# A change to a kernel

A Trainium2 kernel in raw Bass. Each change is traced through the code before it is run; then its result is given, and at the end why.

## The inputs

From the reference program:

~~~python
kernel_name = 'mk_flamingo_gated_d4_seqx_r8_6b99dd'
~~~

The reference program's inputs, by name, type and shape:

~~~text
x: float32 [8, 256, 128]
ctx_1024: float32 [8, 512, 128]
itok_BxS_8_8191: int32 [8, 256]
itok_BxS2_1_8191: int32 [8, 512]
mask_BxSxS2_if1: int32 [8, 256, 512]
mask_SxS2_bk0: bool [256, 512]
mask_BxS2_bk1: bool [8, 512]
g_xattn: float32 [4]
g_ffn: float32 [4]
L0_xattn_Wq: float32 [128, 128]
L0_xattn_bq: float32 [128]
L0_xattn_Wk: float32 [128, 128]
L0_xattn_bk: float32 [128]
L0_xattn_Wv: float32 [128, 128]
L0_xattn_bv: float32 [128]
L0_xattn_Wo: float32 [128, 128]
L0_xattn_bo: float32 [128]
L0_ffn_Wg: float32 [128, 8]
L0_ffn_W1: float32 [8, 128, 512]
L0_ffn_b1: float32 [8, 512]
L0_ffn_W2: float32 [8, 512, 128]
L0_ffn_b2: float32 [8, 128]
L1_xattn_w_query: float32 [128, 16, 64]
L1_xattn_b_query: float32 [16, 1, 64]
L1_xattn_w_value: float32 [128, 16, 64]
L1_xattn_b_value: float32 [16, 1, 64]
L1_xattn_w_key: float32 [128, 16, 64]
L1_xattn_b_key: float32 [16, 1, 64]
L1_xattn_w_projection: float32 [16, 128, 64]
L1_xattn_b_projection: float32 [1, 128]
L1_ffn_rhs: float32 [128, 128]
L2_xattn_W_q: float32 [128, 128]
L2_xattn_W_k: float32 [128, 128]
L2_xattn_W_v: float32 [128, 128]
L2_xattn_W_o: float32 [128, 128]
L2_ffn_router_W: float32 [128, 15]
L2_ffn_router_b: float32 [15]
L2_ffn_sW1: float32 [128, 128]
L2_ffn_sb1: float32 [128]
L2_ffn_sW2: float32 [128, 128]
L2_ffn_sb2: float32 [128]
L2_ffn_eW1: float32 [15, 128, 128]
L2_ffn_eb1: float32 [15, 128]
L2_ffn_eW2: float32 [15, 128, 128]
L2_ffn_eb2: float32 [15, 128]
L3_xattn_Wq: float32 [128, 128]
L3_xattn_bq: float32 [128]
L3_xattn_Wk: float32 [128, 128]
L3_xattn_bk: float32 [128]
L3_xattn_Wv: float32 [128, 128]
L3_xattn_bv: float32 [128]
L3_xattn_Wo: float32 [128, 128]
L3_xattn_bo: float32 [128]
L3_ffn_weight: float32 [128, 128]
L3_ffn_bias: float32 [128]
~~~

## The kernel

This version passes the check below. Parts that the changes do not touch are left out, as marked.

~~~python
from contextlib import ExitStack
import numpy as np
import concourse.bass as bass
from concourse import mybir
P = 128
B, S, S2, D = 8, 256, 512, 128
NTILE = B * S // P
QT = S // P
KT = S2 // P
CHUNK = 512
NCHUNK = B * S // CHUNK
HEADS = 16
# ... lines 13 to 22 left out
class Phase:
    used = []
    def __init__(self, nc, name):
        self.nc, self.name, self.stack = nc, name, ExitStack()
# ... lines 27 to 31 left out
    def sb(self, name, shape, dt=F32):
        return self.stack.enter_context(self.nc.sbuf_tensor(f"{self.name}_{name}", shape, dt))
    def ps(self, name, shape, dt=F32):
        return self.stack.enter_context(self.nc.psum_tensor(f"{self.name}_{name}", shape, dt))
    def sem(self, name):
        handle = self.nc.alloc_semaphore(f"{self.name}_{name}")
        Phase.used.append(handle)
        return handle
    @staticmethod
    def clear_used(nc):
        nc.clear_and_free_semaphores(Phase.used)
        nc.all_engine_barrier()
        Phase.used.clear()
    def block(self):
        return self.nc.Block(no_gpsimd_drain=True)
# ... lines 47 to 52 stand in the diff
        ones_done, cast_done = ph.sem("ones_done"), ph.sem("cast_done")
        raw_gates = ph.sb("raw_gates", [P, 8])
        res.qkv_in, res.ctx_in = ph.sem("qkv_in"), [ph.sem(f"ctx_in{i}") for i in range(CTX_LOADS)]
# ... lines 56 to 58 left out
        with ph.block() as block:
            @block.sync
            def _(sp):
                sp.dma_start(res.b_raw[:], io["b_rows"].unsqueeze(0)).then_inc(bias_in, 16)
# ... lines 63 to 68 left out
                for i in range(CTX_LOADS):
                    n = NTILE // CTX_LOADS
                    sp.dma_start(res.ctxT[:, n * i:n * i + n], io["ctxT"].rearrange("d (t n c) -> d t n c", n=P, c=2)[:, n * i:n * i + n]).then_inc(res.ctx_in[i], 16)
# ... lines 72 to 92 left out
            def _(dve):
                dve.memset(res.ones[:], 1.0).then_inc(ones_done, 1)
                dve.memset(res.onesb[:], 1.0).then_inc(ones_done, 1)
                dve.wait_ge(loaded, 16)
                dve.tensor_copy(res.identb[:], res.ident[:]).then_inc(cast_done, 1)
                dve.wait_ge(cast_done, 1)
                dve.wait_ge(ones_done, 2)
                for c in range(NCHUNK):
# ... lines 101 to 106 stand in the diff
        dve.bn_stats(res.stats[:, tile, :].rearrange("p o s -> p (o s)"), res.X[:, tile, :].rearrange("p o d -> p (o d)")).then_inc(stats_done, 1)
    dve.wait_ge(stats_done, base + n)
# ... lines 109 to 111 left out
def norm_phase(nc, io, res, name, transposed=True, router=None):
    with Phase(nc, name) as ph:
        std = ph.sb("std", [P, NTILE])
        r0 = ph.sb("r0", [P, NTILE])
        rr = ph.sb("rr", [P, NTILE])
# ... lines 117 to 122 stand in the diff
            @block.vector
            def _(dve):
# ... lines 125 to 151 left out
            def _(act):
                act.wait_ge(var_done, 1)
                act.activation(std[:], var_eps[:], ACT.Sqrt).then_inc(std_done, 1)
                if transposed:
                    for c in range(NCHUNK):
                        act.wait_ge(turned, c + 1)
                        act.copy(res.xnT[:, c * CHUNK:(c + 1) * CHUNK], psT[c % 2][:]).then_inc(copied, 1)
# ... lines 159 to 161 left out
                if router:
                    router.sync(sp)
# ... lines 164 to 169 stand in the diff
                        pe.wait_ge(xn_done, 3 * c + 3)
                        pe.wait_ge(xn_pool, c + 1)
# ... lines 172 to 180 left out
def store_phase(nc, io, res):
    with Phase(nc, "store") as ph:
        stored = ph.sem("stored")
        with ph.block() as block:
            @block.sync
            def _(sp):
                sp.dma_start(io["out"].rearrange("(t p) d -> p t d", p=P), res.X[:]).then_inc(stored, 16)
                sp.wait_ge(stored, 16)
# ... lines 189 to 191 left out
def layer0_attention(nc, io, res):
    scale = 1.0 / float(np.sqrt(L0_E))
    with Phase(nc, "a0") as ph:
        O = ph.sb("O", [P, NTILE, D])
        attend_layer0(nc, io, res, ph, O, scale)
        with Phase(nc, "a0o") as po:
            project_out(nc, io, res, po, O, "L0_WoT", "L0_bo", res.gates[:, 0:1], res.queue)
def attend_layer0(nc, io, res, outer, O, scale):
    n_chunks = B * S2 // CHUNK
    ctxT = res.ctxT
    LEAD = 4
    wide_scale = 1.0 / float(np.sqrt(WIDE_E))
# ... lines 204 to 210 stand in the diff
        m0 = [ph.sb(f"m0_{i}", full) for i in range(2)]
        sc = [ph.sb(f"sc_{i}", full) for i in range(2)]
# ... lines 213 to 217 left out
        osum = ph.sb("osum", [P, 2, rows])
# ... lines 219 to 225 stand in the diff
        minus_i = ph.sb("minus_i", [P, P], BF16)
        psF = ph.ps("psF", [P, 6 * rows])
        psS = ph.ps("psS", [P, 2 * rows])
        psV = ph.ps("psV", [P, 2 * rows])
        psP = [ph.ps(f"psP{i}", [P, CHUNK]) for i in range(2)]
        psK = ph.ps("psK", [P, CHUNK])
        m1 = ph.ps("m1", full)
        rec = m1[:, 0].rearrange("p h s -> p (h s)")[:, 0:rows]
        psR = psK[0:1, 0:D]
        qkv_made, qkv_out = ph.sem("qkv_made"), ph.sem("qkv_out")
# ... lines 236 to 248 stand in the diff
            return v.rearrange("p (o s h) -> p o h s", o=1, h=L0_HEADS).to_broadcast(full)
# ... lines 250 to 257 left out
        with ph.block() as block:
# ... lines 259 to 285 left out
            def _(sp):
                sp.dma_start(res.wq1[:], io["L1_wq"]).then_inc(w_in, 16)
                sp.dma_start(w1k[:], io["L1_wk"]).then_inc(w_in, 16)
                sp.dma_start(w1v[:], io["L1_wv"]).then_inc(w_in, 16)
# ... lines 290 to 297 left out
                with sp.Fori(0, n_chunks) as n:
                    one = bass.ds(n, 1)
                    for g in range(W_PAIRS // 2):
                        sp.wait_ge(wide_out, n_wide * n + 2 * g + 2)
                        sp.dma_start(res.wide_k[one, :, 2 * g:2 * g + 2].rearrange("o p a k -> (o p) a k"), k_stage[g][:]).then_inc(wk_stored[g], 16)
                    for l in range(2):
                        sp.wait_ge(k_cut[l], 3 * n + 3)
                        for part in range(3):
# ... lines 306 to 312 stand in the diff
            def _(pe):
                def wide(n, i):
                    m = n * n_wide + i
                    if m >= 2:
                        pe.wait_ge(wide_out, m - 1)
                    keys = ctxT[:, 2 * n:2 * n + 2].rearrange("d t n c -> d (t n c)")
                    if i < W_PAIRS:
                        pe.matmul(psP[m % 2][:], w1k[:, i * P:(i + 1) * P], keys, start=True, stop=True).then_inc(wide_made, 1)
                    else:
                        k, c = (i - W_PAIRS) // VC, (i - W_PAIRS) % VC
                        pe.matmul(psP[m % 2][:], keys[:, k * P:(k + 1) * P], w1v[:, c * CHUNK:(c + 1) * CHUNK], start=True, stop=True).then_inc(wide_made, 1)
                def keys_made(n, l):
# ... lines 325 to 328 left out
                    keys = ctxT[:, 2 * n:2 * n + 2].rearrange("d t n c -> d (t n c)")
# ... lines 330 to 411 left out
            def _(act):
# ... lines 413 to 415 left out
                def copy_qkv(t):
                    act.wait_ge(qkv_made, t + 1)
                    act.copy(first_of(t), psF[:]).then_inc(qkv_out, 1)
                def cut(n, l, part, first):
# ... lines 420 to 422 left out
                    act.copy(parts[l][:, part, :], psK[:]).then_inc(k_cut[l], 1)
                def wide_keys(n, g, first):
                    if not first:
                        act.wait_ge(wk_stored[g], 16 * n)
                    for p in range(2 * g, 2 * g + 2):
                        act.wait_ge(wide_made, n * n_wide + p + 1)
                        act.activation(k_stage[g][:, p % 2, :], psP[p % 2][:], ACT.Identity, bias=b1k[:, p:p + 1]).then_inc(wide_out, 1)
                def wide_values(n, k, first):
                    if not first:
                        act.wait_ge(wv_stored[k], 16 * n)
                    for c in range(VC):
                        i = W_PAIRS + k * VC + c
                        act.wait_ge(wide_made, n * n_wide + i + 1)
                        act.copy(v_stage[k][:, c * CHUNK:(c + 1) * CHUNK], psP[i % 2][:]).then_inc(wide_out, 1)
# ... lines 437 to 440 left out
                act.copy(res.bias_row1[:], psR).then_inc(row_out, 1)
                act.activation(res.q_bias[:], b1q[:], ACT.Identity, scale=wide_scale).then_inc(bias_out, 1)
                def pair(i, ahead, first=False):
# ... lines 444 to 454 left out
                    cut(i, 1, 2, first)
# ... lines 456 to 462 stand in the diff
                    pair(i, True)
# ... lines 464 to 468 left out
            def _(dve):
# ... lines 470 to 483 left out
                def back(t, b, first=False):
# ... lines 485 to 487 left out
                    dve.tensor_tensor(pv1[:], ex[b][:], spread_kv(psV[:]), ALU.mult).then_inc(pv1_done, 1)
# ... lines 489 to 496 left out
                    dve.tensor_tensor(O[:, bass.ds(t, 1), :].rearrange("p o (r e) -> p (o r) e", e=L0_E),
                                      osum[:].rearrange("p e r -> p r e"),
                                      rec.unsqueeze(2).to_broadcast([P, rows, L0_E]), ALU.mult).then_inc(norm_done, 1)
# ... lines 500 to 508 left out
def project_out(nc, io, res, ph, O, wo_name, bo_name, gate, constants):
    wo = ph.sb("wo", [P, D])
    bo = ph.sb("bo", [P, D])
    OT = [ph.sb(f"OT{i}", [P, CHUNK]) for i in range(2)]
    psT = [ph.ps(f"psT{i}", [P, CHUNK]) for i in range(2)]
# ... lines 514 to 529 stand in the diff
                if c >= 2:
                    pe.wait_ge(copied, c - 1)
# ... lines 532 to 536 left out
            for c in range(NCHUNK):
# ... lines 538 to 542 left out
                for k in range(4):
                    y = psY[c % 2][:, k * P:(k + 1) * P]
# ... lines 545 to 548 left out
        def _(act):
            for c in range(NCHUNK):
                act.wait_ge(turned, c + 1)
                if c >= 2:
                    act.wait_ge(projected, c - 1)
# ... lines 554 to 559 stand in the diff
                x = res.X[:, 4 * c:4 * c + 4, :].rearrange("p t d -> p (t d)")
                dve.scalar_tensor_tensor(x, psY[c % 2][:], gate, x, ALU.mult, ALU.add).then_inc(added, 1)
# ... lines 562 to 564 left out
L0_EXPERTS, L0_HIDDEN, L0_CAPACITY = 8, 512, 256
ROW_HALVES = L0_CAPACITY // P
class QueueConstants:
    def __init__(self, ph):
        self.wg, self.iota = ph.sb("wg", [P, L0_EXPERTS]), ph.sb("iota", [P, L0_EXPERTS])
        self.tri_f, self.tri = ph.sb("tri_f", [P, P]), ph.sb("tri", [P, P], BF16)
        self.lane, self.tile_no = ph.sb("lane", [P, 1]), ph.sb("tile_no", [P, NTILE])
        self.place_f, self.place = ph.sb("place_f", [P, L0_CAPACITY]), ph.sb("place", [P, L0_CAPACITY], BF16)
    def sync(self, sp, io, sem):
        sp.dma_start(self.wg[:], io["L0_Wg"]).then_inc(sem, 16)
        sp.dma_start(self.iota[:], io["c_iota"][0:L0_EXPERTS].partition_broadcast(P)).then_inc(sem, 16)
        sp.dma_start(self.tri_f[:], io["c_tri"]).then_inc(sem, 16)
        sp.dma_start(self.lane[:], io["c_lane"].unsqueeze(1)).then_inc(sem, 16)
        sp.dma_start(self.tile_no[:], io["c_iota"].partition_broadcast(P)).then_inc(sem, 16)
        sp.dma_start(self.place_f[:], io["c_place"].partition_broadcast(P)).then_inc(sem, 16)
        sp.wait_ge(sem, 96)
class Router:
    def __init__(self, ph, io, res, E, top_k, w_name, b_name, constants=None):
        self.constants = constants
        self.io, self.res, self.E, self.top_k, self.w_name, self.b_name = io, res, E, top_k, w_name, b_name
        self.wide = [P, NTILE, E]
        if constants:
            self.wg, self.iota = constants.wg, constants.iota
        else:
            self.wg, self.bg, self.iota = ph.sb("wg", [P, E]), ph.sb("bg", [P, E]), ph.sb("iota", [P, E])
        self.prob = ph.sb("prob", [P, NTILE, E])
        self.top, self.den, self.rec = ph.sb("top", [P, NTILE]), ph.sb("den", [P, NTILE]), ph.sb("rec", [P, NTILE])
        self.val, self.idx, self.idxf = ph.sb("val", [P, NTILE, 8]), ph.sb("idx", [P, NTILE, 8], U32), ph.sb("idxf", [P, NTILE, 8])
        self.onehot = ph.sb("onehot", [P, top_k, NTILE, E])
        self.psL = ph.ps("psL", [P, NTILE, E])
        self.w_in, self.logits, self.biased, self.topped, self.shifted, self.exped, self.summed, self.inverted, self.normed = (
            ph.sem(n) for n in ("router_in", "logits", "biased", "topped", "shifted", "exped", "summed", "inverted", "normed"))
        self.sorted_, self.indexed, self.floated, self.hot = (ph.sem(n) for n in ("sorted", "indexed", "floated", "hot"))
# ... lines 598 to 603 left out
    def sync(self, sp):
        io, E, w_name, b_name = self.io, self.E, self.w_name, self.b_name
        if self.constants:
            return
        sp.dma_start(self.wg[:], io[w_name]).then_inc(self.w_in, 16)
        sp.dma_start(self.iota[:], io["c_iota"][0:E].partition_broadcast(P)).then_inc(self.w_in, 16)
        if b_name:
            sp.dma_start(self.bg[:], io[b_name].partition_broadcast(P)).then_inc(self.w_in, 16)
    def scalar(self, act):
        act.wait_ge(self.shifted, 1)
        act.activation(self.prob[:], self.prob[:], ACT.Exp).then_inc(self.exped, 1)
    def vector(self, dve):
# ... lines 616 to 619 left out
        if b_name:
            dve.tensor_tensor(self.prob[:], self.psL[:], self.bg[:].unsqueeze(1).to_broadcast(wide), ALU.add).then_inc(self.biased, 1)
# ... lines 622 to 626 left out
        dve.tensor_tensor(self.prob[:], self.prob[:], self.top[:].unsqueeze(2).to_broadcast(wide), ALU.subtract).then_inc(self.shifted, 1)
# ... lines 628 to 632 left out
        dve.tensor_tensor(self.prob[:], self.prob[:], self.rec[:].unsqueeze(2).to_broadcast(wide), ALU.mult).then_inc(self.normed, 1)
# ... lines 634 to 641 left out
        dve.wait_ge(self.floated, 1)
        for k in range(top_k):
# ... lines 644 to 654 stand in the diff
        with Phase(nc, "f0r") as ph:
            router = Router(ph, io, res, E, 2, "L0_Wg", None, res.queue)
            norm_phase(nc, io, res, "n1", router=router)
            queue_up(nc, io, res, ph, router, xn_dram, y_dram, weight, token, target)
        queued_experts(nc, io, res, xn_dram, y_dram, weight, token, target)
def queue_up(nc, io, res, ph, router, xn_dram, y_dram, weight, token, target):
    E, capacity = L0_EXPERTS, L0_CAPACITY
# ... lines 662 to 668 stand in the diff
    psC = [ph.ps(f"psC{k}", wide) for k in range(2)]
    psT = ph.ps("psT", [P, E])
    psTab = ph.ps("psTab", [3 * E, capacity])
    psI = ph.ps("psI", [P, ROW_HALVES, 3 * E])
# ... lines 673 to 675 left out
    parts = ph.sb("parts", [P, 2, NTILE, 3, E], BF16)
    hot = ph.sb("hot", [P, 2, NTILE, capacity], BF16)
# ... lines 678 to 705 stand in the diff
            last.then_inc(counted, 1)
            for k in range(2):
                pe.matmul(psC[k][:], queue.tri[:], chose[:, k], start=True, stop=False, skip_group_check=True)
                for t in range(NTILE - 1):
                    last = pe.matmul(psC[k][:, t + 1:, :], res.onesb[:], chose[:, k, t:t + 1, :].to_broadcast([P, NTILE - 1 - t, E]),
# ... lines 711 to 720 left out
            for half in range(ROW_HALVES):
                last = pe.transpose(psI[:, half, :], table[:, half * P:(half + 1) * P], res.ident[0:3 * E, 0:3 * E])
# ... lines 723 to 729 stand in the diff
                    pool.tensor_scalar(row_no[:, half, e:e + 1], queue.lane[:], float(2 * N_TOKENS + e * capacity + half * P + 2 * P), None,
# ... lines 731 to 733 left out
            for k in range(2):
                pool.tensor_tensor(parts[:, k, :, 0, :], onehot[:, k], tile_one[:].unsqueeze(2).to_broadcast(wide), ALU.mult).then_inc(parts_made, 1)
                pool.tensor_tensor(parts[:, k, :, 1, :], onehot[:, k], queue.lane[:].unsqueeze(2).to_broadcast(wide), ALU.mult).then_inc(parts_made, 1)
                pool.tensor_scalar(parts[:, k, :, 2, :], onehot[:, k], float(k), None, ALU.mult).then_inc(parts_made, 1)
        @block.vector
        def _(dve):
# ... lines 740 to 752 left out
            for k in range(2):
# ... lines 754 to 757 left out
                else:
                    dve.tensor_tensor(count[:, 1], psC[1][:], first[:].unsqueeze(1).to_broadcast(wide), ALU.add).then_inc(step, 1)
# ... lines 760 to 775 left out
            dve.wait_ge(rows_named, 1 + E * ROW_HALVES)
# ... lines 777 to 793 left out
def queued_experts(nc, io, res, xn_dram, y_dram, weight, token, target):
    E, H = L0_EXPERTS, L0_HIDDEN
    HC = H // P
    C = L0_CAPACITY
    AHEAD = 4
    with Phase(nc, "f0e") as ph:
# ... lines 800 to 803 left out
        xg = ph.sb("xg", [P, E, ROW_HALVES, D])
        xgT = [ph.sb(f"xgT{i}", [P, C]) for i in range(2)]
        hT = [ph.sb(f"hT{i}", [P, HC, C]) for i in range(2)]
        y = ph.sb("y", [P, E, ROW_HALVES, D])
# ... lines 808 to 818 stand in the diff
            def _(sp):
# ... lines 820 to 823 left out
                    sp.dma_start(b2[b][0:1, :], io["L0_b2"][e:e + 1]).then_inc(w_in[b], 16)
# ... lines 825 to 833 stand in the diff
                    sp.dma_start(yg[:, 4 * c:4 * c + 4].rearrange("p t k d -> p t (k d)"),
                                 rows.rearrange("(t p k) d -> p t (k d)", p=P, k=2)).then_inc(y_in[c], 16)
            @block.gpsimd
            def _(pool):
                def gather(e):
                    for r in range(ROW_HALVES):
# ... lines 840 to 843 left out
                for e in range(E):
                    pool.wait_ge(y_copied, e + 1)
                    for r in range(ROW_HALVES):
                        pool.indirect_dma_start(out=y_dram, out_offset=bass.IndirectOffsetOnAxis(ap=target[:, r, e:e + 1], axis=0),
# ... lines 848 to 851 left out
            def _(pe):
                def turn(e):
                    pe.wait_ge(x_in[e], 16 * ROW_HALVES)
                    if e >= 2:
                        pe.wait_ge(x_copied, e - 1)
# ... lines 857 to 862 stand in the diff
                    if e + 1 < E:
# ... lines 864 to 866 left out
                    for k in range(HC):
# ... lines 868 to 873 stand in the diff
                        pe.matmul(psY[b][:, r, :], res.ones[:], b2[b][:], start=True, stop=False)
                        for k in range(HC):
                            pe.wait_ge(acted, e * HC + k + 1)
                            last = pe.matmul(psY[b][:, r, :], hT[b][:, k, r * P:(r + 1) * P], w2[b][:, k, :], start=False, stop=(k == HC - 1))
# ... lines 878 to 883 stand in the diff
                    if e >= 2:
                        act.wait_ge(made, e - 1)
# ... lines 886 to 894 left out
            def _(dve):
# ... lines 896 to 900 left out
                for b in range(2):
                    dve.memset(b2[b][:], 0.0).then_inc(zeroed, 1)
                copy_x(0)
                for e in range(E):
# ... lines 905 to 911 stand in the diff
                        dve.scalar_tensor_tensor(res.X[:, t, :], yg[:, t, 0, :], weight[:, 0, t:t + 1], res.X[:, t, :],
# ... lines 913 to 920 left out
class SharedRouter(Router):
    def __init__(self, ph, io, res, combine):
        super().__init__(ph, io, res, 15, 3, "L2_router_W", "L2_router_b")
        self.combine = combine
        self.mask = ph.sb("mask", [P, NTILE, 15])
        self.shared_done, self.step = ph.sem("shared_done"), ph.sem("route_step")
    def shared(self, dve):
        dve.tensor_copy(self.combine[:, 0, :], self.res.gates[:, 6:7].to_broadcast([P, NTILE])).then_inc(self.shared_done, 1)
# ... lines 929 to 940 left out
class DenseRouter(SharedRouter):
    def __init__(self, ph, io, res, combine):
        super().__init__(ph, io, res, combine)
        E = L2_EXPERTS
        self.w1, self.w2 = ph.sb("w1", [P, E, D]), ph.sb("w2", [P, E, D])
        self.b1, self.b2 = ph.sb("b1", [P, E]), ph.sb("b2", [E, D])
        self.weights_in = [ph.sem(f"weights_in{g}") for g in range(L2_LOADS)]
    def sync(self, sp):
        super().sync(sp)
        io, n = self.io, L2_EXPERTS // L2_LOADS
        sp.dma_start(self.b1[:], io["L2_b1"]).then_inc(self.weights_in[0], 16)
        sp.dma_start(self.b2[:], io["L2_b2"]).then_inc(self.weights_in[0], 16)
        for g in range(L2_LOADS):
            some = slice(n * g, n * g + n)
            sp.dma_start(self.w1[:, some, :], io["L2_W1"][some].rearrange("e d h -> d e h")).then_inc(self.weights_in[g], 16)
            sp.dma_start(self.w2[:, some, :], io["L2_W2"][some].rearrange("e h d -> h e d")).then_inc(self.weights_in[g], 16)
def layer2_experts(nc, io, res):
    E = L2_EXPERTS
    LEAD, H_RING, B2_TURN = 3, 3, 6
    with Phase(nc, "f2") as outer:
# ... lines 961 to 963 left out
        with Phase(nc, "f2e") as ph:
# ... lines 965 to 970 left out
            psY = [ph.ps(f"psY{i}", [P, 4, D]) for i in range(2)]
            psB = ph.ps("psB", [P, 4, D])
            hidden, acted, made, added = (ph.sem(n) for n in ("hidden", "acted", "made", "added"))
            c_turned, c_copied, b2_made, b2_added = (ph.sem(n) for n in ("c_turned", "c_copied", "b2_made", "b2_added"))
            with ph.block() as block:
                @block.tensor
                def _(pe):
                    def hide(e, c):
# ... lines 979 to 983 left out
                        pe.matmul(psH[n % H_RING][:], w1[:, e, :], res.xnT[:, c * CHUNK:(c + 1) * CHUNK], start=True, stop=True).then_inc(hidden, 1)
                    def give(e, c):
# ... lines 986 to 992 left out
                        last.then_inc(made, 1)
# ... lines 994 to 1020 left out
                def _(act):
                    def hide(e):
                        if e == 0:
                            act.wait_ge(weights_in[0], 64)
                        for c in range(NCHUNK):
                            n = e * NCHUNK + c
                            if e > LEAD:
                                act.wait_ge(made, (e - LEAD - 1) * NCHUNK + c + 1)
                            act.wait_ge(hidden, n + 1)
                            act.activation(hT[e % (LEAD + 1)][:, c * CHUNK:(c + 1) * CHUNK], psH[n % H_RING][:], ACT.Relu, bias=b1[:, e:e + 1]).then_inc(acted, 1)
                            if e == B2_TURN + LEAD:
                                act.wait_ge(c_turned, c + 1)
                                act.copy(cT[:, 4 * c:4 * c + 4, :], psB[0:E]).then_inc(c_copied, 1)
# ... lines 1034 to 1037 left out
                def _(dve):
                    router.shared(dve)
                    router.vector(dve)
                    for e in range(E):
                        for c in range(NCHUNK):
                            m = e * NCHUNK + c
                            dve.wait_ge(made, m + 1)
# ... lines 1045 to 1062 left out
HEAD_E = D // HEADS
PAIRS = HEADS // 2
# ... lines 1065 to 1074 left out
HALF = HEADS // 2
class LayerTwo:
    name, weights, keys, q_bias = "a2", "L2", 0, False
    scale = 1.0 / float(np.sqrt(HEAD_E))
    gate, sink, slopes = 2, 1.0, True
class LayerThree:
    name, weights, keys, q_bias = "a3", "L3", 1, True
# ... lines 1082 to 1085 left out
class NarrowBuffers:
    def __init__(self, nc, ph):
        self.k_op = [ph.sb(f"k_op{i}", [P, PAIRS, S2], BF16) for i in range(RING)]
        self.q_op = [ph.sb(f"q_op{i}", [P, PAIRS, S], BF16) for i in range(RING)]
        self.values = [ph.sb(f"values{i}", [P, KT, HEADS, V_COLS]) for i in range(RING)]
        self.wq, self.wv, self.wo = ([ph.sb(f"{n}{i}", [P, D]) for i in range(2)] for n in ("wq", "wv", "wo"))
        self.bq, self.bv, self.bo = ph.sb("bq", [P, 1]), ph.sb("bv", [P, 1]), ph.sb("bo", [1, D])
        self.pos_scr = nc.dram_tensor("pos_parts", [B, 3, S2], BF16).ap()
# ... lines 1094 to 1107 left out
class NarrowConstants:
    def __init__(self, ph, nb, keys):
        self.nb = nb
        self.slopes, self.slopes_b = ph.sb("slopes", [9, HEADS, S]), ph.sb("slopes_b", [9, HEADS, S], BF16)
        self.pos = ph.sb("pos", [B, S2], I32)
        self.posf, self.posr = ph.sb("posf", [B, S2]), ph.sb("posr", [B, S2])
        self.pos_parts = ph.sb("pos_parts", [B, 3, S2], BF16)
        self.const_in, self.filled, self.ones_set = (ph.sem(n) for n in ("const_in", "filled", "ones_set"))
        self.slopes_cut, self.pos_cut, self.placed, self.weights_in = (ph.sem(n) for n in ("slopes_cut", "pos_cut", "placed", "weights_in"))
        self.keys, self.ones_made, nb.first_keys = keys, ph.sem("ones_made"), ph.sem("first_keys")
    def sync(self, sp, io):
        nb = self.nb
        sp.dma_start(self.pos[:], io["key_pos"]).then_inc(self.const_in, 16)
        sp.dma_start(self.slopes[:], io["c_slopes"]).then_inc(self.const_in, 16)
        for i, w in enumerate(("L2", "L3")):
            for tile, name in ((nb.wq, "_WqT"), (nb.wv, "_WvT"), (nb.wo, "_WoT")):
                sp.dma_start(tile[i][:], io[w + name]).then_inc(self.weights_in, 16)
        sp.dma_start(nb.bq[:], io["L3_bq"].unsqueeze(1)).then_inc(self.weights_in, 16)
        sp.dma_start(nb.bv[:], io["L3_bv"].unsqueeze(1)).then_inc(self.weights_in, 16)
        sp.dma_start(nb.bo[:], io["L3_bo"].unsqueeze(0)).then_inc(self.weights_in, 16)
        sp.wait_ge(self.pos_cut, 5)
        sp.dma_start(nb.pos_scr, self.pos_parts[:]).then_inc(self.placed, 16)
        sp.wait_ge(self.slopes_cut, 1)
        for r in range(RING):
            for j in range(2):
                at = j * GROUP_ROWS + HEAD_ROWS
                sp.dma_start(nb.q_op[r][at:at + 9], self.slopes_b[:, j * PAIRS:(j + 1) * PAIRS, :]).then_inc(self.placed, 16)
        sp.wait_ge(self.ones_made, 1)
        nb.load_keys(sp, self.keys, 0, 0, nb.first_keys)
        sp.wait_ge(self.placed, 16 * (2 * RING + 1))
        nb.load_positions(sp, 0, 0, nb.first_keys)
        sp.wait_ge(self.weights_in, 16 * 9)
    def scalar(self, act):
        act.wait_ge(self.const_in, 32)
        act.copy(self.slopes_b[:], self.slopes[:]).then_inc(self.slopes_cut, 1)
        act.wait_ge(self.slopes_cut, 1)
# ... lines 1144 to 1174 left out
class MaskConstants:
    def __init__(self, ph, nb, io, keys):
        self.nb, self.io = nb, io
        self.tri_i, self.triT_i = ph.sb("tri_i", [P, QT, S2], U8), ph.sb("triT_i", [P, KT, S], U8)
        self.padT_i, self.pad_i = ph.sb("padT_i", [P, B, KT], U8), ph.sb("pad_i", [P, B, S2], U8)
        self.mask_in, self.mask_done = ph.sem("mask_in"), ph.sem("mask_done")
        self.keys, nb.first_keys = keys, ph.sem("first_keys")
    def gpsimd(self, pool):
        nb, io = self.nb, self.io
# ... lines 1184 to 1197 left out
def narrow_attention(nc, io, res, cfg):
    rows = HEAD_ROWS + (9 if cfg.slopes else 0)
    with Phase(nc, cfg.name) as ph:
# ... lines 1201 to 1260 left out
        with ph.block() as block:
# ... lines 1262 to 1335 left out
            def _(pe):
# ... lines 1337 to 1403 left out
                def step(v, r, turn, inner=False):
                    take_max, take_exp, finish = inner or v < B, inner or v >= 1, inner or v >= 2
# ... lines 1406 to 1460 left out
            def _(act):
# ... lines 1462 to 1479 left out
                def step(v, r, turn, inner=False):
                    take_max, take_exp, finish = inner or v < B, inner or v >= 1, inner or v >= 2
# ... lines 1482 to 1500 left out
            def _(dve):
# ... lines 1502 to 1550 left out
                def step(v, r, turn, inner=False):
                    take_max, take_exp, finish = inner or v < B, inner or v >= 1, inner or v >= 2
# ... lines 1553 to 1580 left out
WIDE_E = 64
WIDE_V = HEADS * WIDE_E
W_PAIRS = HEADS // 2
VC = WIDE_V // CHUNK
def layer1_attention(nc, io, res):
# ... lines 1586 to 1589 left out
    with Phase(nc, "a1") as ph:
# ... lines 1591 to 1609 left out
        psQ, psT, psY = psX[:, 0:S], psX[0:HALF * QT, S:S + P], psX[:, S:2 * S]
        k_in, v_in = ([ph.sem(f"{n}{i}") for i in range(2)] for n in ("k_in", "v_in"))
        part_in, part_cast = [ph.sem(f"part_in{i}") for i in range(K_RING)], ph.sem("part_cast")
        zeroed, q_made, q_cast = ph.sem("zeroed"), ph.sem("q_made"), ph.sem("q_cast")
# ... lines 1614 to 1642 left out
        with ph.block() as block:
# ... lines 1644 to 1708 left out
            def _(pe):
# ... lines 1710 to 1764 left out
                def step(v, r, turn, inner=False):
                    take_max, take_exp, finish = inner or v < B, inner or v >= 1, inner or v >= 2
# ... lines 1767 to 1814 left out
            def _(act):
# ... lines 1816 to 1830 left out
                def step(v, r, turn, inner=False):
                    take_max, take_exp, finish = inner or v < B, inner or v >= 1, inner or v >= 2
# ... lines 1833 to 1857 left out
            def _(dve):
# ... lines 1859 to 1877 left out
                def step(v, r, turn, inner=False):
                    take_max, take_exp, finish = inner or v < B, inner or v >= 1, inner or v >= 2
# ... lines 1880 to 1910 left out
def layer1_int8(nc, io, res):
    with Phase(nc, "q1") as ph:
# ... lines 1913 to 1925 left out
        psY = [ph.ps(f"psY{i}", [P, 4, D]) for i in range(2)]
        w_in, step, w_turned, w_copied = (ph.sem(n) for n in ("w_in", "step", "w_turned", "w_copied"))
        x_step, w_rounded, stats_done, aggr_done = (ph.sem(n) for n in ("x_step", "w_rounded", "stats_done", "aggr_done"))
        rounded, turned, copied, made, scaled, added = (ph.sem(n) for n in ("rounded", "turned", "copied", "made", "scaled", "added"))
        with ph.block() as block:
# ... lines 1931 to 1938 left out
            def _(dve):
# ... lines 1940 to 1970 left out
                for c in range(NCHUNK):
                    dve.wait_ge(made, c + 1)
# ... lines 1973 to 1984 left out
            def _(pe):
# ... lines 1986 to 1997 left out
                for c in range(NCHUNK):
# ... lines 1999 to 2006 left out
                    last.then_inc(made, 1)
            @block.scalar
            def _(act):
                for c in range(NCHUNK):
                    act.wait_ge(turned, c + 1)
                    act.copy(xq[:, c * CHUNK:(c + 1) * CHUNK], psT[c % 2][:]).then_inc(copied, 1)
                ahead.scalar(act)
def layer3_ternary(nc, io, res):
    with Phase(nc, "q3") as ph:
# ... lines 2016 to 2028 left out
        psY = [ph.ps(f"psY{i}", [P, 4, D]) for i in range(2)]
        w_in, step, x_reduced, x_turned, x_topped, w_reduced, w_summed = (
            ph.sem(n) for n in ("w_in", "step", "x_reduced", "x_turned", "x_topped", "w_reduced", "w_summed"))
        rounded, ternary, turned, copied, made, scaled, added = (
            ph.sem(n) for n in ("rounded", "ternary", "turned", "copied", "made", "scaled", "added"))
        with ph.block() as block:
# ... lines 2035 to 2039 left out
            def _(dve):
# ... lines 2041 to 2063 left out
                for c in range(NCHUNK):
                    dve.wait_ge(made, c + 1)
# ... lines 2066 to 2073 left out
            def _(pe):
# ... lines 2075 to 2088 left out
                for c in range(NCHUNK):
# ... lines 2090 to 2095 left out
                    last.then_inc(made, 1)
            @block.scalar
            def _(act):
                for c in range(NCHUNK):
                    act.wait_ge(turned, c + 1)
                    act.copy(xq[:, c * CHUNK:(c + 1) * CHUNK], psT[c % 2][:]).then_inc(copied, 1)
# ... lines 2102 to 2142 left out
def build(nc, io):
    res = Resident()
    with Phase(nc, "res") as ph:
        res.X = ph.sb("X", [P, NTILE, D])
        res.xn = ph.sb("xn", [P, NTILE, D])
        res.xnT = ph.sb("xnT", [P, NTILE * P])
        res.stats, res.mv = ph.sb("stats", [P, NTILE, 6]), ph.sb("mv", [P, NTILE, 2])
        res.gates = ph.sb("gates", [P, 8])
        res.ident = ph.sb("ident", [P, P])
        res.identb = ph.sb("identb", [P, P], BF16)
        res.ones = ph.sb("ones", [P, P])
        res.onesb = ph.sb("onesb", [P, P], BF16)
        with Phase(nc, "ahead") as pa:
            res.wq1 = pa.sb("wq1", [P, WIDE_V])
            res.q_bias = pa.sb("q_bias", [P, W_PAIRS])
            res.wo1 = pa.sb("wo1", [P, W_PAIRS, D])
            res.bias_row1 = pa.sb("bias_row1", [1, D])
            res.keys = [nc.dram_tensor(f"keys{i}", [B, 2, 3, HEAD_E, PAIRS, S2], BF16).ap() for i in (2, 3)]
# ... lines 2161 to 2175 stand in the diff
        with Phase(nc, "narrow") as pn:
# ... lines 2177 to 2181 left out
            Phase.clear_used(nc)
            with Phase(nc, "masks") as pm:
# ... lines 2184 to 2194 left out
    io = {
        "x": a["x"].reshape(B * S, D),
        "ctxT": np.ascontiguousarray(a["ctx_1024"].reshape(B * S2, D).T),
        "g_xattn": a["g_xattn"], "g_ffn": a["g_ffn"],
        "c_ident": np.eye(P, dtype=np.float32),
    }
# ... lines 2201 to 2209 left out
        io[name] = io[name].reshape(D, PAIRS, 2, HEAD_E).transpose(0, 2, 3, 1).reshape(D, D)
    for name in ("L3_bq", "L3_bk"):
        io[name] = io[name].reshape(PAIRS, 2, HEAD_E).transpose(1, 2, 0).reshape(D)
# ... lines 2213 to 2219 left out
    io = {n: nc.dram_tensor(f"in_{n}", v.shape, mybir.dt.from_np(v.dtype), kind="ExternalInput").ap() for n, v in arrays.items()}
# ... lines 2221 to 2224 left out
~~~

## The check

Each version is built for the chip and then run in the instruction-level simulator with its race detector on. The run must end, and the outputs must be finite and agree with the reference within bounds. A version can fail by a data race, a semaphore race, a deadlock, NaN or inf, wrong values, a read of memory that it has not written, or a refusal by the build. The simulator fills memory that was never written with NaN and refuses most reads of bytes that still belong to an earlier tile.

## Change 1, to the kernel above

~~~diff
--- before.py
+++ after.py
@@ -47,6 +47,7 @@
 class Resident:
     pass
 CTX_LOADS = 4
+IDLE_MATMULS = 36
 def load_phase(nc, io, res):
     with Phase(nc, "load") as ph:
         loaded, gates_in, gates_done = ph.sem("loaded"), ph.sem("gates_in"), ph.sem("gates_done")
@@ -101,6 +102,9 @@
                     dve.wait_ge(x_in[c], 16)
                     tile_stats(dve, res, 4 * c, 4, 4 * c, stats_done, aggr_done)
                 dve.wait_ge(aggr_done, NTILE)
+def keep_busy(pe, res, bank, n):
+    for _ in range(n):
+        pe.matmul(bank, res.identb[:], res.onesb[:], start=True, stop=True)
 def tile_stats(dve, res, t, n, base, stats_done, aggr_done):
     for k in range(n):
         tile = bass.ds(t + k, 1)
@@ -117,6 +121,7 @@
         rstd = ph.sb("rstd", [P, NTILE])
         var_eps = ph.sb("var_eps", [P, NTILE])
         psT = [ph.ps(f"psT{i}", [P, CHUNK]) for i in range(2)]
+        psI = ph.ps("psI", [P, P])
         var_done, std_done, newton = ph.sem("var_done"), ph.sem("std_done"), ph.sem("newton")
         xn_done, xn_pool, turned, copied = ph.sem("xn_done"), ph.sem("xn_pool"), ph.sem("turned"), ph.sem("copied")
         with ph.block() as block:
@@ -164,6 +169,7 @@
             @block.tensor
             def _(pe):
                 if transposed:
+                    keep_busy(pe, res, psI[:], IDLE_MATMULS)
                     for c in range(NCHUNK):
                         if c >= 2:
                             pe.wait_ge(copied, c - 1)
@@ -204,7 +210,7 @@
     full = [P, L0_GROUPS, L0_HEADS, L0_KEYS]
     rows = L0_GROUPS * L0_HEADS
     k_stage = [outer.sb(f"k_stage{i}", [P, 2, S2]) for i in range(4)]
-    v_stage = [outer.sb(f"v_stage{i}", [P, WIDE_V]) for i in range(KT)]
+    v_stage = [outer.sb(f"v_stage{i}", [P, WIDE_V]) for i in range(KT - 1)]
     parts = [outer.sb(f"parts{i}", [P, 3, CHUNK], BF16) for i in range(2)]
     with Phase(nc, "a0a") as ph:
         first = ph.sb("first", [P, NTILE, 6 * rows])
@@ -219,7 +225,7 @@
         m0_done, m1_done, add_done, max_done = (ph.sem(n) for n in ("m0_done", "m1_done", "add_done", "max_done"))
         sub_done, exp_done, pv0_done, pv1_done = (ph.sem(n) for n in ("sub_done", "exp_done", "pv0_done", "pv1_done"))
         den_done, rec_done, osum_done, norm_done = (ph.sem(n) for n in ("den_done", "rec_done", "osum_done", "norm_done"))
-        w1k, w1v = ph.sb("w1k", [P, WIDE_V]), ph.sb("w1v", [P, WIDE_V])
+        w1k, w1v = ph.sb("w1k", [P, WIDE_V]), res.w1v
         b1q, b1k = ph.sb("b1q", [P, W_PAIRS]), ph.sb("b1k", [P, W_PAIRS])
         b1v, b1p = ph.sb("b1v", [P, W_PAIRS]), ph.sb("b1p", [1, D])
         wk = [ph.sb(f"wk{i}", [P, D]) for i in range(2)]
@@ -236,13 +242,13 @@
         second_made, v_second_made = ph.sem("second_made"), ph.sem("v_second_made")
         w_in, row_made, row_out, bias_out = ph.sem("w_in"), ph.sem("row_made"), ph.sem("row_out"), ph.sem("bias_out")
         wide_made, wide_out = ph.sem("wide_made"), ph.sem("wide_out")
-        wk_stored, wv_stored = [ph.sem(f"wk_stored{i}") for i in range(4)], [ph.sem(f"wv_stored{i}") for i in range(KT)]
+        wk_stored, wv_stored = [ph.sem(f"wk_stored{i}") for i in range(4)], [ph.sem(f"wv_stored{i}") for i in range(KT - 1)]
         minus_done = ph.sem("minus_done")
         k_made, k_cut = [ph.sem(f"k_made{i}") for i in range(2)], [ph.sem(f"k_cut{i}") for i in range(2)]
         k_stored = [ph.sem(f"k_stored{i}") for i in range(2)]
         res.stores = [(s, 96) for s in k_stored] + [(s, 16) for s in wk_stored + wv_stored]
         n_w = 10
-        n_wide = W_PAIRS + KT * VC
+        n_wide = W_PAIRS + (KT - 1) * VC
         def spread_q(v):
             return v.rearrange("p (l h o) -> p l h o", h=L0_HEADS, o=1).to_broadcast(full)
         def spread_kv(v):
@@ -306,7 +312,7 @@
                             for j in range(2):
                                 sp.dma_start(res.keys[l][one, j, part].rearrange("o e t k -> (o e t) k"),
                                              parts[l][j * GROUP_ROWS:(j + 1) * GROUP_ROWS, part, :]).then_inc(k_stored[l], 16)
-                    for k in range(KT):
+                    for k in range(KT - 1):
                         sp.wait_ge(wide_out, n_wide * n + W_PAIRS + VC * (k + 1))
                         sp.dma_start(res.wide_v[one, :, k].rearrange("o p c -> (o p) c"), v_stage[k][:]).then_inc(wv_stored[k], 16)
             @block.tensor
@@ -456,7 +462,7 @@
                     wide_values(i, 1, first)
                     if ahead:
                         copy_qkv(2 * i + LEAD + 1)
-                    for k in range(2, KT):
+                    for k in range(2, KT - 1):
                         wide_values(i, k, first)
                 pair(0, True, True)
                 with act.Fori(1, n_chunks - LEAD // 2) as i:
@@ -514,16 +520,20 @@
     psY = [ph.ps(f"psY{i}", [P, CHUNK]) for i in range(2)]
     w_in, turned, copied, projected, added = (ph.sem(n) for n in ("w_in", "turned", "copied", "projected", "added"))
     stats_done, aggr_done, zeroed = ph.sem("stats_done"), ph.sem("aggr_done"), ph.sem("zeroed")
-    constants_in = ph.sem("constants_in")
+    constants_in, y_zeroed = ph.sem("constants_in"), ph.sem("y_zeroed")
+    zeros = ph.sb("zeros", [P, 2 * D])
     with ph.block() as block:
         @block.sync
         def _(sp):
             sp.dma_start(wo[:], io[wo_name]).then_inc(w_in, 16)
-            sp.wait_ge(zeroed, 1)
+            sp.wait_ge(zeroed, 2)
             sp.dma_start(bo[0:1, :], io[bo_name].unsqueeze(0)).then_inc(w_in, 16)
             for sem, count in res.stores:
                 sp.wait_ge(sem, count * (B * S2 // CHUNK))
+            sp.dma_start(res.y_dram[0:2 * NTILE * P].rearrange("(p n k) d -> p n (k d)", p=P, k=2),
+                         zeros[:].unsqueeze(1).to_broadcast([P, NTILE, 2 * D])).then_inc(y_zeroed, 16)
             constants.sync(sp, io, constants_in)
+            sp.wait_ge(y_zeroed, 16)
         @block.tensor
         def _(pe):
             def turn(c):
@@ -554,6 +564,7 @@
                 act.copy(OT[c % 2][:], psT[c % 2][:]).then_inc(copied, 1)
         @block.vector
         def _(dve):
+            dve.memset(zeros[:], 0.0).then_inc(zeroed, 1)
             dve.memset(bo[:], 0.0).then_inc(zeroed, 1)
             for c in range(NCHUNK):
                 dve.wait_ge(projected, c + 1)
@@ -644,11 +655,37 @@
             dve.tensor_tensor(self.onehot[:, k], self.iota[:].unsqueeze(1).to_broadcast(wide),
                               self.idxf[:, :, k:k + 1].to_broadcast(wide), ALU.is_equal).then_inc(self.hot, 1)
         dve.wait_ge(self.hot, top_k)
+class LateValues:
+    def __init__(self, ph, res, chunks, banks=None):
+        self.res, self.chunks = res, chunks
+        self.stage = [ph.sb(f"late{j}", [P, WIDE_V]) for j in range(len(chunks))]
+        self.ps = banks or [ph.ps(f"psV{i}", [P, CHUNK]) for i in range(2)]
+        self.made, self.out, self.stored = ph.sem("late_made"), ph.sem("late_out"), ph.sem("late_stored")
+    def tensor(self, pe):
+        for j, n in enumerate(self.chunks):
+            keys = self.res.ctxT[:, 2 * n:2 * n + 2].rearrange("d t n c -> d (t n c)")[:, (KT - 1) * P:KT * P]
+            for c in range(VC):
+                m = VC * j + c
+                if m >= 2:
+                    pe.wait_ge(self.out, m - 1)
+                pe.matmul(self.ps[m % 2][:], keys, self.res.w1v[:, c * CHUNK:(c + 1) * CHUNK], start=True, stop=True).then_inc(self.made, 1)
+    def scalar(self, act):
+        for j in range(len(self.chunks)):
+            for c in range(VC):
+                m = VC * j + c
+                act.wait_ge(self.made, m + 1)
+                act.copy(self.stage[j][:, c * CHUNK:(c + 1) * CHUNK], self.ps[m % 2][:]).then_inc(self.out, 1)
+    def sync(self, sp):
+        for j, n in enumerate(self.chunks):
+            sp.wait_ge(self.out, VC * (j + 1))
+            sp.dma_start(self.res.wide_v[n, :, KT - 1], self.stage[j][:]).then_inc(self.stored, 16)
+    def finish(self, sp):
+        sp.wait_ge(self.stored, 16 * len(self.chunks))
 def layer0_experts(nc, io, res):
     E = L0_EXPERTS
     with Phase(nc, "f0") as outer:
         xn_dram = nc.dram_tensor("f0_xn", [NTILE * P, D], F32).ap()
-        y_dram = nc.dram_tensor("f0_y", [2 * NTILE * P + E * L0_CAPACITY, D], F32).ap()
+        y_dram = res.y_dram
         weight = outer.sb("weight", [P, 2, NTILE])
         token = outer.sb("token", [P, ROW_HALVES, E], I32)
         target = outer.sb("target", [P, ROW_HALVES, E], I32)
@@ -662,7 +699,6 @@
     wide, flat = [P, NTILE, E], [P, 2, NTILE]
     N_TOKENS = NTILE * P
     queue, onehot, val, idxf = res.queue, router.onehot, router.val, router.idxf
-    zeros = ph.sb("zeros", [P, 2 * D])
     tile_one = ph.sb("tile_one", [P, NTILE])
     row_no = ph.sb("row_no", [P, ROW_HALVES, E])
     chose = ph.sb("chose", [P, 2, NTILE, E], BF16)
@@ -678,28 +714,29 @@
     table = ph.sb("table", [3 * E, capacity])
     tile_rows, lane_rows = ph.sb("tile_rows", [P, ROW_HALVES, E]), ph.sb("lane_rows", [P, ROW_HALVES, E])
     empty, away = ph.sb("empty", [P, ROW_HALVES, E]), ph.sb("away", [P, ROW_HALVES, E])
-    xn_out, y_zeroed, zero_made = ph.sem("xn_out"), ph.sem("y_zeroed"), ph.sem("zero_made")
+    xn_out = ph.sem("xn_out")
     counted, step, parts_made, hot_made = ph.sem("counted"), ph.sem("step"), ph.sem("parts_made"), ph.sem("hot_made")
     tabled, table_out, table_turned = ph.sem("tabled"), ph.sem("table_out"), ph.sem("table_turned")
     iota_cast, row_made, ones_cast, rows_named = ph.sem("iota_cast"), ph.sem("row_made"), ph.sem("ones_cast"), ph.sem("rows_named")
+    late = LateValues(ph, res, range(B // 2))
     with ph.block() as block:
         @block.sync
         def _(sp):
             sp.dma_start(xn_dram.rearrange("(t p) d -> p t d", p=P), res.xn[:]).then_inc(xn_out, 16)
-            sp.wait_ge(zero_made, 1)
-            sp.dma_start(y_dram[0:2 * N_TOKENS].rearrange("(p n k) d -> p n (k d)", p=P, k=2),
-                         zeros[:].unsqueeze(1).to_broadcast([P, NTILE, 2 * D])).then_inc(y_zeroed, 16)
+            late.sync(sp)
             sp.wait_ge(xn_out, 16)
-            sp.wait_ge(y_zeroed, 16)
+            late.finish(sp)
         @block.scalar
         def _(act):
             act.copy(queue.tri[:], queue.tri_f[:]).then_inc(ones_cast, 1)
             act.copy(queue.place[:], queue.place_f[:]).then_inc(iota_cast, 1)
             router.scalar(act)
+            late.scalar(act)
             act.wait_ge(router.hot, 2)
             act.copy(chose[:], onehot[:]).then_inc(ones_cast, 1)
         @block.tensor
         def _(pe):
+            late.tensor(pe)
             pe.wait_ge(ones_cast, 2)
             for t in range(NTILE):
                 last = pe.matmul(psT[:], res.onesb[:], chose[:, 0, t, :], start=(t == 0), stop=(t == NTILE - 1))
@@ -723,7 +760,6 @@
             last.then_inc(table_turned, 1)
         @block.gpsimd
         def _(pool):
-            pool.memset(zeros[:], 0.0).then_inc(zero_made, 1)
             pool.tensor_scalar(tile_one[:], queue.tile_no[:], 1.0, None, ALU.add).then_inc(rows_named, 1)
             for e in range(E):
                 for half in range(ROW_HALVES):
@@ -808,11 +844,13 @@
         yg = ph.sb("yg", [P, NTILE, 2, D])
         psT = [ph.ps(f"psT{i}", [P, C]) for i in range(2)]
         psH = [ph.ps(f"psH{i}", [P, C]) for i in range(4)]
-        psY = [ph.ps(f"psY{i}", [P, ROW_HALVES, D]) for i in range(2)]
+        banks = [ph.ps(f"psY{i}", [P, CHUNK]) for i in range(2)]
+        psY = [bank[:, 0:ROW_HALVES * D].rearrange("p (r d) -> p r d", d=D) for bank in banks]
         w_in, x_in = [ph.sem(f"w_in{i}") for i in range(2)], [ph.sem(f"x_in{e}") for e in range(E)]
         turned, x_copied, hidden, acted = ph.sem("turned"), ph.sem("x_copied"), ph.sem("hidden"), ph.sem("acted")
         made, y_copied, scattered = ph.sem("made"), ph.sem("y_copied"), ph.sem("scattered")
         y_in = [ph.sem(f"y_in{c}") for c in range(NCHUNK)]
+        late = LateValues(ph, res, range(B // 2, B), banks)
         weighted, added, zeroed, stats_done, aggr_done = ph.sem("weighted"), ph.sem("added"), ph.sem("zeroed"), ph.sem("stats_done"), ph.sem("aggr_done")
         with ph.block() as block:
             @block.sync
@@ -825,9 +863,11 @@
                 sp.wait_ge(zeroed, 2)
                 load(0, 0)
                 load(1, 1)
+                late.sync(sp)
                 for e in range(2, E):
                     sp.wait_ge(made, e - 1)
                     load(e, e % 2)
+                late.finish(sp)
                 sp.wait_ge(scattered, 16 * ROW_HALVES * E)
                 for c in range(NCHUNK):
                     rows = y_dram[2 * c * CHUNK:2 * (c + 1) * CHUNK]
@@ -857,6 +897,7 @@
                     for r in range(ROW_HALVES):
                         last = pe.transpose(psT[e % 2][:, r * P:(r + 1) * P], xg[:, e, r, :], res.ident[:])
                     last.then_inc(turned, 1)
+                late.tensor(pe)
                 turn(0)
                 for e in range(E):
                     b = e % 2
@@ -868,6 +909,8 @@
                         if e > 0:
                             pe.wait_ge(acted, (e - 1) * HC + k + 1)
                         pe.matmul(psH[k][:], w1[b][:, k * P:(k + 1) * P], xgT[b][:], start=True, stop=True).then_inc(hidden, 1)
+                    if e == 0:
+                        pe.wait_ge(late.out, VC * len(late.chunks))
                     if e >= 2:
                         pe.wait_ge(y_copied, e - 1)
                     for r in range(ROW_HALVES):
@@ -878,6 +921,7 @@
                     last.then_inc(made, 1)
             @block.scalar
             def _(act):
+                late.scalar(act)
                 for e in range(E):
                     b = e % 2
                     act.wait_ge(w_in[b], 64 * (e // 2 + 1))
@@ -905,7 +949,7 @@
                     if e + 1 < E:
                         copy_x(e + 1)
                     dve.wait_ge(made, e + 1)
-                    dve.tensor_copy(y[:, e], psY[e % 2][:]).then_inc(y_copied, 1)
+                    dve.tensor_copy(y[:, e], psY[e % 2]).then_inc(y_copied, 1)
                 for c in range(NCHUNK):
                     dve.wait_ge(y_in[c], 16)
                     for t in range(4 * c, 4 * c + 4):
@@ -2161,15 +2205,16 @@
             res.wide_k = nc.dram_tensor("wide_k", [B, P, W_PAIRS, S2], F32).ap()
             res.wide_v = nc.dram_tensor("wide_v", [B, P, KT, WIDE_V], F32).ap()
             res.queue = QueueConstants(pa)
+            res.y_dram = nc.dram_tensor("f0_y", [2 * NTILE * P + L0_EXPERTS * L0_CAPACITY, D], F32).ap()
             with Phase(nc, "l0") as pl:
-                res.ctxT = pl.sb("ctxT", [P, NTILE, P, 2])
+                res.ctxT, res.w1v = pl.sb("ctxT", [P, NTILE, P, 2]), pl.sb("w1v", [P, WIDE_V])
                 res.w_qkv, res.b_parts = pl.sb("w_qkv", [P, 3 * D]), pl.sb("b_parts", [3, 6 * D], BF16)
                 res.b_raw, res.b_cut = pl.sb("b_raw", [1, 6 * D]), pl.sb("b_cut", [1, 3, 6 * D], BF16)
                 load_phase(nc, io, res)
                 norm_phase(nc, io, res, "n0")
                 layer0_attention(nc, io, res)
-            Phase.clear_used(nc)
-            layer0_experts(nc, io, res)
+                Phase.clear_used(nc)
+                layer0_experts(nc, io, res)
             norm_phase(nc, io, res, "n2")
             layer1_attention(nc, io, res)
         Phase.clear_used(nc)
~~~

### Trace

1. The hunks in order.
- `IDLE_MATMULS = 36`, `keep_busy`, and `psI` [P,P] in `norm_phase`: one more PSUM tensor, 36 matmuls before the transposes.
- `v_stage`, `wv_stored`, `n_wide`, the SP loop and the ACT loop go from KT=4 to 3. `w1v` becomes `res.w1v`.
- `project_out`: `zeros`, `y_zeroed`, `zeroed` waited to 2, and the zero fill of `res.y_dram`.
- `LateValues`: stages, two banks, three semaphores. It is used in `queue_up` (chunks 0..3, own banks) and `queued_experts` (chunks 4..7, the psY banks).
- `queue_up` loses `zeros`, `zero_made`, `y_zeroed` and the pool memset.
- `psY` becomes a view of a full bank, and the PE gains a wait at e == 0.
- `build`: `y_dram` moves up, `w1v` joins l0, and `clear_used` and `layer0_experts` move inside `pl`.

2. `pe.matmul(bank, res.identb[:], res.onesb[:], start=True, stop=True)`: who writes the operands? `load_phase` does, with `tensor_copy(res.identb...)` and `memset(res.onesb...)`, and its DVE waits `cast_done` 1 and `ones_done` 2 in its block, before n0, n1 or n2. Both are bf16 in SBUF, 128x128. The output is fp32 PSUM, 512 bytes, in one bank. Nobody reads psI. All 36 writes come from the PE, and the Trainium skill (TensorE page) says matmuls start and complete in program order, so the later transposes with their increments close the rewrites. In n1 the banks are psL, psT x2 and psI: 4 of 8.

3. Early wide values. n_wide was 8+4*2=16 and is now 8+3*2=14. Does bank parity still match? PE uses `psP[m % 2]` with m = 14n+i; ACT uses p%2 and i%2. 14n is even, so they agree. In chunk 0 with k=2, i=12 and 13, ACT waits `wide_made` 13 and 14 and its increments bring `wide_out` to 14. SP waits 14*0+8+2*3=14. In chunk 7 SP waits 98+14=112=8*14. Keys: g=3 waits 14n+8, the eighth output. Ring guard: m=14 waits wide_out 13, which is m=12's copy out of bank 0. Correct.

4. Stage reuse: `act.wait_ge(wv_stored[k], 16 * n)` for k=0..2. k=0 and 1 are called explicitly and k=2 by `range(2, KT - 1)`, so index 3 is never asked for. `res.stores` holds three wv entries, each awaiting 16*8=128, which eight stores supply. The PE calls of `wide` lie in left-out lines; whether they all go through n_wide cannot be seen, and this stays the residual risk.

5. `w1v`: `sp.dma_start(w1v[:], io["L1_wv"])` now lands in `res.w1v`, allocated in pl. The PE in `queue_up` reads it much later. Do the bytes survive? pl encloses `layer0_experts` after the change, so neither ctxT (16 KiB) nor w1v (4 KiB) is freed before the late matmuls. All four ctxT loads are consumed by attention over chunks 0..7.

6. `project_out` zero fill. DVE increments `zeroed` twice, for zeros and bo, and SP waits 2, so neither DMA can precede its memset. Shapes: 4096 rows with p=128, k=2 give n=16, so [128,16,256]; the source is [P,16,256] by broadcast. A source may repeat. `sp.wait_ge(y_zeroed, 16)` closes it before the block ends, long before scatter. The 96 in `constants.sync` is on a different semaphore. Every printed wait for the old `zero_made` and `y_zeroed` in `queue_up` is removed with its increment. `rows_named` still gets 1 from tile_one plus the row loop.

7. `queue_up` liveness. PE: m=0 and 1 are free, m=2 waits out 1. ACT reaches `late.scalar` only after `router.scalar`, which waits `shifted`. Could DVE need this PE before `shifted`? After `late.tensor` the printed PE block has the counting and the `table` transposes, and `shifted` rests on psL logits and the max, so no cycle shows. Then ACT drains 8 copies, waits `hot` 2 and copies chose; `ones_cast` reaches 2 (tri, chose), and PE goes on. SP waits out 2, 4, 6, 8, all reached.

8. Banks there: psL, psC x2, psT, psTab, psI = 6, plus psV x2 = 8 at one bank each. Exactly full, not over. The norm phase's psT and psI are freed, since `norm_phase` has returned. Rewriting psV0 at m=2 follows out>=1; m=7 waits 6, bank 1's previous copy. PE write and ACT read never share a bank.

9. `queued_experts` banks: psT x2, psH x4, banks x2 = 8. The late matmuls use psY's bytes. Could the first psY write hit an uncopied late value? At e == 0 PE waits `late.out` 2*4=8, every copy done. e=1 follows in PE order. DVE reads psY only after `made`, hence after that wait. Neither engine meets ACT in those banks.

10. Cycle check there: `late.scalar` is first on ACT and needs only `late.made`, which PE produces before `turn(0)`. SP does load(0), load(1), then `late.sync` with waits 2..8, then the loads of e>=2. Nothing late depends on a load. Stages have one slot per chunk, so no reuse. `stored` is shared by four DMAs, but only the total 64 is awaited, so no partial count is read.

11. View legality: `bank[:, 0:256].rearrange("p (r d) -> p r d", d=128)` gives [P,2,128]. `psY[b][:, r, :]` and `tensor_copy(y[:, e], psY[e % 2])` match in shape. r=0's group ends before r=1's start=True clears the bank bits, so nothing is lost.

12. Late contents: `[:, (KT - 1) * P:KT * P]` is keys 384..511 of chunk n, the old k=3 slice; weights c*512 are the same, and a plain copy as before. The target `wide_v[n, :, 3]` is [P,1024], equal to the stage. Chunks 0..3 and 4..7 cover B=8, so `layer1_attention` finds all of wide_v written, with `finish` waits before each block ends.

13. Space. Kept through experts: about 31 KiB of l0. Experts add xg 8, y 8, yg 16, hT 8, xgT 2, weights about 8 and late 16, over residents near 26 and ahead near 11: about 135 KiB, well under 208. In attention, v_stage shrinks by 4 KiB. Names carry the prefixes f0r and f0e, so they do not clash.

14. `clear_used` moved inside pl: the semaphores it clears belong to finished phases, and `res.stores` was awaited in `project_out`. The late semaphores are allocated after the clear. Six more are few against the 256 on the core, of which some are reserved.

15. Weighing. No fault is found on printed lines. The riskiest new access is the late use of psY's banks, closed by `pe.wait_ge(late.out, VC * len(late.chunks))`. The remaining doubt is the unseen PE call order of `wide`. The version is expected to pass.

Verdict before the run: it passes the check (chance of passing: 85 in 100).

### Result

The version passed the check. It also gave the right result on a Trainium2 chip.

## Why change 1 passed

A near version failed with a data race:

~~~text
PsumBankConflict: PSUM bank conflict (core 0): Activation READ(f0e_psY1) and the earlier PE WRITE(f0e_psY1) both use PSUM bank 7, partitions 0-31, and nothing orders them: the earlier instruction is PE instruction #625 and engine Activation is only synchronized with PE instructions through #603.
Prior Instruction I-2389 :  PE Matmult out=[dt.float32@f0e_psY1_set:[[512, 128], [1, 128]]] in=[dt.bfloat16@res_onesb_set:[[128, 128], [1, 128]], dt.bfloat16@res_identb_set:[[128, 128], [1, 128]]] start_tensor_calc=True stop_tensor_calc=True tile_size=(128, 128) tile_position=(0, 0) 
[cut]
~~~

From that version to this one:

~~~diff
--- before.py
+++ after.py
@@ -899,5 +899,4 @@
                     last.then_inc(turned, 1)
                 late.tensor(pe)
-                keep_busy(pe, res, psY[1][:, 0, :], IDLE_MATMULS)
                 turn(0)
                 for e in range(E):
~~~

The tightest new place is the reuse of the two `psY` banks in `queued_experts`. The phase fills all eight PSUM banks, and `LateValues` borrows the last two. Its eight matmuls alternate between them and ACT copies each out. The last one, m = 7, goes to `psY1` after `pe.wait_ge(self.out, m - 1)`, which waits only 6. So when `late.tensor(pe)` ends, nothing has told PE that ACT's last two copies are done. Between there and `pe.wait_ge(late.out, VC * len(late.chunks))`, which waits 2*4 = 8, the printed PE writes go to `psT` and `psH`. The first `psY` write follows that wait.

The near version puts `keep_busy(pe, res, psY[1][:, 0, :], IDLE_MATMULS)` into that gap. Its message names an Activation READ of `f0e_psY1` and a PE matmul on `res_onesb` and `res_identb`, the operands of `keep_busy`, with ACT ordered only through PE #603. The read is likely the copy of m = 7. The wait for 8 stands in both versions, but there it came after the 36 matmuls.

The rule that two engines may not touch one bank and quadrant at once is in the Trainium skill's PSUM page; the message applies it to bank 7, partitions 0-31. The near version on a chip: not run.

The trace in hindsight. The forecast was right. Step 9 decided it: it asked whether the first `psY` write could hit an uncopied late value and closed that with the wait for 8 before it. Step 4 left the PE order of the `wide` calls open, as those lines are left out; the pass in the simulator and the right result on the chip settle it for this version. Step 7 leaned partly on left-out DVE lines for what `shifted` needs, and the run ended without deadlock. The trace did not note that `late.tensor` ends with only 6 copies known done, which is the gap the near version fell into.

To carry over. When a helper borrows PSUM banks that another engine copies out, work out how many copies its last wait proves, and check that every later write to those banks, a filler matmul too, follows a wait or a barrier that covers the last copy out of that bank.
